# A change to a kernel

A Trainium2 kernel in raw Bass. Each change is traced through the code before it is run; then its result is given, and at the end why.

## The inputs

The reference program's inputs, by name, type and shape:

~~~text
dense_ctx: float32 [512, 16]
ids: int32 [512, 32]
tbl_0: float32 [1250, 32]
tbl_1: float32 [12500, 32]
tbl_2: float32 [125000, 32]
tbl_3: float32 [12500, 32]
tbl_4: float32 [125000, 32]
tbl_5: float32 [12500, 32]
tbl_6: float32 [12500, 32]
tbl_7: float32 [1000, 32]
tbl_8: float32 [1000, 32]
tbl_9: float32 [12500, 32]
tbl_10: float32 [1000, 32]
tbl_11: float32 [125000, 32]
tbl_12: float32 [125000, 32]
tbl_13: float32 [12500, 32]
tbl_14: float32 [125000, 32]
tbl_15: float32 [125000, 32]
tbl_16: float32 [1000, 32]
tbl_17: float32 [1000, 32]
tbl_18: float32 [12500, 32]
tbl_19: float32 [1000, 32]
tbl_20: float32 [125000, 32]
tbl_21: float32 [1250, 32]
tbl_22: float32 [1000, 32]
tbl_23: float32 [1000, 32]
tbl_24: float32 [1250, 32]
tbl_25: float32 [1250, 32]
tbl_26: float32 [1250, 32]
tbl_27: float32 [1250, 32]
tbl_28: float32 [1000, 32]
tbl_29: float32 [1250, 32]
tbl_30: float32 [1250, 32]
tbl_31: float32 [1000, 32]
W_top1: float32 [272, 512]
b_top1: float32 [512]
W_top2: float32 [512, 256]
b_top2: float32 [256]
W_top3: float32 [256, 1]
L0_rec_filter_0: float32 [1, 1024, 128]
L0_rec_filter_1: float32 [1, 4096, 128]
~~~

## The kernel

This version passes the check below. Lines that stand in the diff are not repeated here, as marked.

~~~python
from contextlib import ExitStack
import numpy as np
import concourse.bass as bass
from concourse import mybir
BATCH, FIELDS, DIM, MAPS = 512, 32, 32, 128
DENSE, HID1, HID2 = 16, 512, 256
P = 128
TILES = BATCH // P
D_GROUP = 4
GROUPS_TILE = DIM // D_GROUP
GROUPS = TILES * GROUPS_TILE
CHUNKS = GROUPS * D_GROUP
SHIFTS = FIELDS // 2
TAIL = FIELDS // 2
KQ = SHIFTS * FIELDS // P
# ... lines 16 to 23 stand in the diff
ACT_N, DVE_N = D_GROUP * ACT_C, D_GROUP * DVE_C
ACT_RING, DVE_RING, PROD_RING = 2, 4, 2 * ACT_C
# ... lines 26 to 42 stand in the diff
        def sb(name, shape, dt=f32):
            return ctx.enter_context(nc.sbuf_tensor("sb_" + name, shape, dt))
        def sem(name):
            return ctx.enter_context(nc.semaphore(name))
        ids_sb = sb("ids", [P, TILES, FIELDS], i32)
        ids_next = sb("ids_next", [P, FIELDS], i32)
        rows_next = sb("rows_next", [P, FIELDS, DIM])
# ... lines 50 to 67 stand in the diff
        c1_lo = sb("c1_lo", [P, 2, D_GROUP * P], f32r)
        w1_raw = sb("w1_raw", [P, FIELDS, MAPS])
        w1_hi = sb("w1_hi", [P, FIELDS * MAPS], f32r)
        w1_lo = sb("w1_lo", [P, FIELDS * MAPS], f32r)
        prod = sb("prod", [P, PROD_RING, BANK])
        gpair = sb("gpair", [P, 2 * BANK])
        gsum = sb("gsum", [P, D_GROUP, BANK])
        gfold = sb("gfold", [P, D_GROUP, BANK // 2])
        acc = sb("acc", [P, 2, D_GROUP, 2 * MAPS])
        c2 = sb("c2", [P, D_GROUP, MAPS])
        s1 = sb("s1", [P, TILES, D_GROUP * P])
        s2 = sb("s2", [P, TILES, D_GROUP * MAPS])
        wt1 = sb("wt1", [P, 2, HID1])
        wt1_d = sb("wt1_d", [DENSE, HID1])
        wt2 = sb("wt2", [P, HID1 // P, HID2])
        wt3 = sb("wt3", [P, HID2 // P])
        bt1 = sb("bt1", [P, HID1 // P])
        bt2 = sb("bt2", [P, HID2 // P])
        dense_sb = sb("dense", [P, TILES, DENSE])
        dense_t = sb("dense_t", [DENSE, BATCH])
        f1 = sb("f1", [P, BATCH])
        f2b = sb("f2b", [P, TILES, MAPS])
        f2 = sb("f2", [P, BATCH])
        s_half = sb("s_half", [P, 2, TILES, 2 * P])
        h1 = sb("h1", [P, HID1 // P, BATCH])
        h2 = sb("h2", [P, HID2 // P, BATCH])
        y_sb = sb("y", [1, BATCH])
        banks = [ctx.enter_context(nc.psum_tensor(f"bank{i}", [P, BANK], f32)) for i in range(8)]
# ... lines 96 to 115 stand in the diff
            sp.dma_start(ids_sb[:, :, :], ids.rearrange("(t p) f -> p t f", p=P)).then_inc(ids_in, 16)
            sp.dma_start(w1_raw[:, :, :], w1.rearrange("(h m) n -> m h n", m=MAPS)).then_inc(w1_in, 16)
            sp.dma_start(wt1[:, :, :], w_top1[0:2 * P, :].rearrange("(k p) n -> p k n", p=P)).then_inc(mlp_in, 16)
            sp.dma_start(wt1_d[:, :], w_top1[2 * P:2 * P + DENSE, :]).then_inc(mlp_in, 16)
            sp.dma_start(wt2[:, :, :], w_top2.rearrange("(k p) n -> p k n", p=P)).then_inc(mlp_in, 16)
            sp.dma_start(wt3[:, :], w_top3.rearrange("(k p) o -> p (k o)", p=P),
                         allow_slow_non_contiguous=True).then_inc(mlp_in, 16)
            sp.dma_start(bt1[:, :], b_top1.rearrange("(k p) -> p k", p=P),
                         allow_slow_non_contiguous=True).then_inc(mlp_in, 16)
# ... lines 125 to 130 stand in the diff
        @block.gpsimd
        def _(pool):
            def wait(semaphore, value):
                if not isinstance(value, int) or value > 0:
                    pool.wait_ge(semaphore, value)
            def settle():
                pool.sem_inc(settled, 1)
            def gather(src_ids, f):
                nc.gpsimd.indirect_dma_start(
                    out=rows_next[:, f, :], out_offset=None, in_=tables[f],
                    in_offset=bass.IndirectOffsetOnAxis(ap=src_ids, axis=0)).then_inc(gathered[f // F_BLOCK], 16)
            def switch_tile(t):
                for block_sem in gathered:
                    pool.wait_ge(block_sem, 16 * F_BLOCK * (t + 1))
                pool.wait_ge(xs_ready, GROUPS_TILE * t)
                pool.wait_ge(row_steps, ROW_STEPS * GROUPS_TILE * t)
                settle()
                nc.gpsimd.tensor_copy(emb[:, :, :], rows_next[:, :, :].rearrange("p f d -> p d f")).then_inc(emb_ready, 1)
                pool.wait_ge(emb_ready, t)
# ... lines 150 to 170 stand in the diff
            def add_products(g, c):
                wait(sums, SUM_N * g + 2 * c)
                if c == 0:
                    wait(folded, g)
                pool.wait_ge(products, ACT_N * g + ACT_C * (c + 1))
                both = prod[:, (c % 2) * ACT_C:(c % 2 + 1) * ACT_C, :].rearrange("p k n -> p (k n)")
                nc.gpsimd.tensor_tensor(out=gpair[:, :], in0=both[:, 0:2 * BANK], in1=both[:, 2 * BANK:4 * BANK],
                                        op=ALU.add).then_inc(sums, 1)
                pool.wait_ge(sums, SUM_N * g + 2 * c + 1)
                nc.gpsimd.tensor_tensor(out=gsum[:, c, :], in0=gpair[:, 0:BANK], in1=gpair[:, BANK:2 * BANK],
                                        op=ALU.add).then_inc(sums, 1)
            def fold(g):
                pool.wait_ge(sums, SUM_N * (g + 1))
                wait(final_steps, 3 * g)
                nc.gpsimd.tensor_tensor(out=gfold[:, :, :], in0=gsum[:, :, 0:BANK // 2], in1=gsum[:, :, BANK // 2:BANK],
                                        op=ALU.add).then_inc(folded, 1)
            nc.gpsimd.memset(ident[:, :], 0.0).then_inc(ident_steps, 1)
            pool.wait_ge(ident_steps, 1)
            nc.gpsimd.affine_select(out=ident[:, :], in_=ident[:, :], compare_op=ALU.not_equal, fill=1.0, base=0,
                                    pattern=[[-1, P]], channel_multiplier=1).then_inc(ident_steps, 1)
            pool.wait_ge(ids_in, 16)
            for f in range(FIELDS):
                gather(ids_sb[:, 0, f:f + 1], f)
            pool.wait_ge(emb_first, BLOCKS)
            stage_rows(0, 0, 0)
            stage_scalars(0, 0)
            stage_rows(1, 1, D_GROUP)
            def batch_tile(t, last):
                for j in range(GROUPS_TILE):
                    g = GROUPS_TILE * t + j
                    for c in range(D_GROUP):
                        q = D_GROUP * j + c
                        if not last:
                            if q == 0:
# ... lines 205 to 222 stand in the diff
            batch_tile(0, False)
            with pool.Fori(1, TILES - 1) as t:
                batch_tile(t, False)
# ... lines 226 to 256 stand in the diff
                    hi, lo = (x[:, parity, c * P:(c + 1) * P] for x in (c1_hi, c1_lo))
# ... lines 258 to 266 stand in the diff
                            k = ACT_C * c + ACT_BANKS.index(hq)
                            if not (first and k < ACT_RING):
                                pe.wait_ge(products, ACT_N * g + k + 1 - ACT_RING)
                            bank, full = ps_act[k % ACT_RING], act_full
                        else:
                            k = DVE_C * c + DVE_BANKS.index(hq)
                            if not (first and k < DVE_RING):
                                pe.wait_ge(stt_done, STT_N * g + H_BANK * (k + 1 - DVE_RING))
                            bank, full = ps_dve[k % DVE_RING], dve_full
                        cols = slice(hq * BANK, (hq + 1) * BANK)
                        nc.tensor.matmul(bank[:, :], hi, w1_hi[:, cols], start=True, stop=False)
                        nc.tensor.matmul(bank[:, :], hi, w1_lo[:, cols], start=False, stop=False)
                        nc.tensor.matmul(bank[:, :], lo, w1_hi[:, cols], start=False, stop=True).then_inc(full, 1)
            def turn_features(tiles):
                part = mlp_part(tiles)
                if part == 0:
                    pe.wait_ge(mlp_in, 16 * MLP_DMAS)
                else:
                    pe.wait_ge(h2_ready, HID2 // P)
                for i, t in enumerate(range(tiles.start, tiles.stop)):
                    last = nc.tensor.transpose(ps_turn[0:DENSE, i * P:(i + 1) * P], dense_sb[:, t, :], ident[:, :])
                last.then_inc(mlp_turned, 1)
                pe.wait_ge(mlp_fold, 4 * (part + 1))
                for i, t in enumerate(range(tiles.start, tiles.stop)):
                    last = nc.tensor.transpose(ps_c1[:, i * P:(i + 1) * P], f2b[:, t, :], ident[:, :])
                last.then_inc(mlp_turned, 1)
            def mlp(tiles):
                part, cols = mlp_part(tiles), slice(tiles.start * P, tiles.stop * P)
                n = cols.stop - cols.start
                pe.wait_ge(mlp_copied, 2 * (part + 1))
                for m in range(HID1 // P):
                    if m == 2:
                        pe.wait_ge(products, ACT_N * GROUPS)
                    if m == 2 and part:
                        pe.wait_ge(y_ready, part)
                    maps, bank = slice(m * P, (m + 1) * P), banks[m]
                    nc.tensor.matmul(bank[:, 0:n], wt1[:, 0, maps], f1[:, cols], start=True, stop=False)
                    nc.tensor.matmul(bank[:, 0:n], wt1[:, 1, maps], f2[:, cols], start=False, stop=False)
                    nc.tensor.matmul(bank[:, 0:n], wt1_d[:, maps], dense_t[:, cols], start=False, stop=True).then_inc(h1_full, 1)
                for m in range(HID2 // P):
                    for k in range(HID1 // P):
                        if m == 0:
                            pe.wait_ge(h1_ready, HID1 // P * part + max(k, 1) + 1)
                        last = nc.tensor.matmul(banks[m][:, 0:n], wt2[:, k, m * P:(m + 1) * P], h1[:, k, cols],
                                                start=k == 0, stop=k == HID1 // P - 1)
                    last.then_inc(h2_full, 1)
                for k in range(HID2 // P):
                    pe.wait_ge(h2_ready, HID2 // P * part + k + 1)
                    last = nc.tensor.matmul(banks[2][0:1, 0:n], wt3[:, k:k + 1], h2[:, k, cols], start=k == 0, stop=k == HID2 // P - 1)
# ... lines 316 to 365 stand in the diff
                            continue
                        i = ACT_BANKS.index(hq)
                        k = ACT_C * c + i
                        if i == 0 and (c >= 2 or not first):
                            act.wait_ge(sums, SUM_N * g + 2 * (c - 2) + 1)
                        act.wait_ge(act_full, ACT_N * g + k + 1)
                        for j in range(H_BANK):
                            h = hq * H_BANK + j
                            cols = slice(j * MAPS, (j + 1) * MAPS)
                            last_product = nc.scalar.activation(prod[:, k % PROD_RING, cols], ps_act[k % ACT_RING][:, cols],
                                                                ACT.Copy, scale=xs[:, parity, c, h:h + 1])
                        last_product.then_inc(products, 1)
            def copy_features(tiles):
                part, cols = mlp_part(tiles), slice(tiles.start * P, tiles.stop * P)
                n = cols.stop - cols.start
                act.wait_ge(mlp_turned, 2 * part + 1)
# ... lines 382 to 394 stand in the diff
                part, cols = mlp_part(tiles), slice(tiles.start * P, tiles.stop * P)
                n = cols.stop - cols.start
                if part:
                    copy_features(tiles)
                for m in range(HID1 // P):
                    act.wait_ge(h1_full, HID1 // P * part + m + 1)
                    nc.scalar.activation(h1[:, m, cols], banks[m][:, 0:n], ACT.Relu, bias=bt1[:, m:m + 1]).then_inc(h1_ready, 1)
                for m in range(HID2 // P):
                    act.wait_ge(h2_full, HID2 // P * part + m + 1)
                    nc.scalar.activation(h2[:, m, cols], banks[m][:, 0:n], ACT.Relu, bias=bt2[:, m:m + 1]).then_inc(h2_ready, 1)
                act.wait_ge(y_full, part + 1)
# ... lines 406 to 429 stand in the diff
            for i in range(BLOCKS):
                fields = slice(i * F_BLOCK, (i + 1) * F_BLOCK)
                dve.wait_ge(gathered[i], 16 * F_BLOCK)
# ... lines 433 to 442 stand in the diff
                nc.vector.scalar_tensor_tensor(out=c1_lo[:, parity, :], in0=ps_c1[:, :], scalar=0.0,
                                               in1=c1_hi[:, parity, :].bitcast(f32), op0=ALU.max,
                                               op1=ALU.subtract).then_inc(lo_ready, 1)
                dve.wait_ge(c1_free, n)
                nc.vector.scalar_tensor_tensor(out=s1[:, tile, :], in0=ps_c1[:, :], scalar=0.0, in1=s1[:, tile, :],
                                               op0=ALU.max, op1=ALU.add).then_inc(c1_free, 1)
            def finish(n, parity, tile, step):
                if step == 0:
                    dve.wait_ge(folded, n + 1)
                    nc.vector.tensor_tensor(out=acc[:, parity, :, :], in0=acc[:, parity, :, :], in1=gfold[:, :, :],
                                            op=ALU.add).then_inc(final_steps, 1)
                elif step == 1:
                    dve.wait_ge(final_steps, 3 * n + 1)
                    nc.vector.tensor_tensor(out=c2[:, :, :], in0=acc[:, parity, :, 0:MAPS],
                                            in1=acc[:, parity, :, MAPS:2 * MAPS], op=ALU.add).then_inc(final_steps, 1)
                else:
                    dve.wait_ge(final_steps, 3 * n + 2)
                    nc.vector.scalar_tensor_tensor(out=s2[:, tile, :], in0=c2[:, :, :].rearrange("p d n -> p (d n)"),
                                                   scalar=0.0, in1=s2[:, tile, :], op0=ALU.max,
                                                   op1=ALU.add).then_inc(final_steps, 1)
            def group(g, parity, tile_next, tile_before, first=False, last=False):
                dve.wait_ge(xs_ready, g + 1)
                for c in range(D_GROUP):
                    if c == D_GROUP - 1 and not first:
# ... lines 467 to 474 stand in the diff
                            fold_features(EARLY)
                        if hq in ACT_BANKS:
                            continue
                        k = DVE_C * c + DVE_BANKS.index(hq)
                        if c == 1 and not first and k > DVE_C:
                            finish(g - 1, 1 - parity, tile_before, k - DVE_C - 1)
                        dve.wait_ge(dve_full, DVE_N * g + k + 1)
                        bank = ps_dve[k % DVE_RING]
                        for j in range(H_BANK):
                            h = hq * H_BANK + j
                            half = acc[:, parity, c, (i % 2) * MAPS:(i % 2 + 1) * MAPS]
                            source = bank[:, j * MAPS:(j + 1) * MAPS]
                            x_h = xs[:, parity, c, h:h + 1]
                            if i < 2:
                                ins = nc.vector.tensor_scalar(half, source, x_h, None, ALU.mult)
                            else:
                                dve.wait_ge(stt_done, STT_N * g + H_BANK * k + j - 1)
                                ins = nc.vector.scalar_tensor_tensor(out=half, in0=source, scalar=x_h, in1=half,
                                                                     op0=ALU.mult, op1=ALU.add)
                            ins.then_inc(stt_done, 1)
                            i += 1
            def fold_features(tiles):
                part = mlp_part(tiles)
                f1_t = f1[:, :].rearrange("p (t b) -> p t b", t=TILES)
                for m, (src, dst) in enumerate(((s2, f2b[:, tiles, :]), (s1, f1_t[:, tiles, :]))):
                    nc.vector.tensor_tensor(out=s_half[:, m, tiles, :], in0=src[:, tiles, 0:2 * P],
                                            in1=src[:, tiles, 2 * P:4 * P], op=ALU.add).then_inc(mlp_fold, 1)
                    dve.wait_ge(mlp_fold, 4 * part + 2 * m + 1)
                    nc.vector.tensor_tensor(out=dst, in0=s_half[:, m, tiles, 0:P], in1=s_half[:, m, tiles, P:2 * P],
                                            op=ALU.add).then_inc(mlp_fold, 1)
            dve.wait_ge(sums_zeroed, 2)
            for kq in range(KQ):
                make_pairs(0, kq)
            low_part(0, 0, 0)
            group(0, 0, 0, 0, first=True)
            with dve.Fori(0, (GROUPS - 2) // 2) as i:
                group(2 * i + 1, 1, (i + 1) // 4, i // 4)
                group(2 * i + 2, 0, (2 * i + 3) // 8, (2 * i + 1) // 8)
            group(GROUPS - 1, 1, None, TILES - 1, last=True)
            dve.wait_ge(stt_done, STT_N * GROUPS)
            for step in range(3):
                finish(GROUPS - 1, 1, TILES - 1, step)
            dve.wait_ge(final_steps, 3 * GROUPS)
            fold_features(LATE)
def kernel(**inputs):
    import concourse.bacc as bacc
    from concourse.bass_utils import run_bass_kernel_spmd
    nc = bacc.Bacc("TRN2", target_bir_lowering=False, num_devices=1)
    h, k = np.arange(FIELDS)[None, :], np.arange(SHIFTS + 1)[:, None]
# ... lines 524 to 546 stand in the diff
~~~

## The check

Each version is built for the chip and then run in the instruction-level simulator with its race detector on. The run must end, and the outputs must be finite and agree with the reference within bounds. A version can fail by a data race, a semaphore race, a deadlock, NaN or inf, wrong values, a read of memory that it has not written, or a refusal by the build. The simulator fills memory that was never written with NaN and refuses most reads of bytes that still belong to an earlier tile.

## Change 1, to the kernel above

~~~diff
--- before.py
+++ after.py
@@ -16,8 +16,7 @@
 BANK = 512
 H_BANK = BANK // MAPS
 HQ = FIELDS // H_BANK
-LOW_ROW = 3 * FIELDS
-TAIL_ROW = 2 * FIELDS
+TAIL_ROWS = 4 * TAIL
 ACT_BANKS = (0, 2, 4, 6)
 DVE_BANKS = tuple(hq for hq in range(HQ) if hq not in ACT_BANKS)
 ACT_C, DVE_C = len(ACT_BANKS), len(DVE_BANKS)
@@ -26,17 +25,20 @@
 STT_N = DVE_N * H_BANK
 SUM_N = 2 * D_GROUP
 assert ACT_C == 4 and ACT_N % ACT_RING == 0 and DVE_N % DVE_RING == 0 and ACT_N % PROD_RING == 0
-TURN_AT = {(0, 0): 0, (0, 3): 1, (0, 6): 2, (1, 3): 3, (1, 7): 4, (2, 3): 5}
-USES = 2 + KQ
+TURN_AT = (2, 7)
+EVACUATE_AT = (3, 0)
+PAIRS_AT = {(0, 3): 0, (0, 5): 1, (0, 7): 2, (1, 3): 3}
+LOADS = 2 * (P // FIELDS)
 L1_AT = {(1, 1): 0, (1, 5): 1, (2, 1): 2, (2, 5): 3, (2, 7): 4}
 HIGH_AT, LOW_AT = (3, 0), (3, 1)
 BLOCKS = 4
 F_BLOCK = FIELDS // BLOCKS
+GATHER_CHUNKS = 22
 EARLY = slice(0, TILES - 1)
 LATE = slice(TILES - 1, TILES)
 def mlp_part(tiles):
     return 0 if tiles == EARLY else 1
-def cin_tower(nc, dense, ids, tables, w_top1, b_top1, w_top2, b_top2, w_top3, w0_a, w0_b, select, w1, out):
+def cin_tower(nc, dense, ids, tables, w_top1, b_top1, w_top2, b_top2, w_top3, w0_a, w0_b, w1, out):
     f32, f32r, i32 = mybir.dt.float32, mybir.dt.float32r, mybir.dt.int32
     ALU, ACT = mybir.AluOpType, mybir.ActivationFunctionType
     with ExitStack() as ctx:
@@ -50,18 +52,18 @@
         emb = sb("emb", [P, DIM, FIELDS])
         xs = sb("xs", [P, 2, D_GROUP, FIELDS])
         tail_raw = sb("tail_raw", [P, D_GROUP, TAIL])
-        rows = sb("rows", [P, 2, D_GROUP, P], f32r)
-        rows_t = sb("rows_t", [P, D_GROUP * P], f32r)
+        tails = sb("tails", [P, 2, D_GROUP * TAIL_ROWS], f32r)
+        tails_t = sb("tails_t", [P, 2 * P], f32r)
+        x_rows = sb("x_rows", [P, 2, P])
+        x_t = sb("x_t", [P, P])
         x_own = sb("x_own", [P, D_GROUP * P])
         pairs = sb("pairs", [P, KQ, D_GROUP * P])
-        select_raw = sb("select_raw", [P, 1 + KQ, P])
-        select_r = sb("select_r", [P, 1 + KQ, P], f32r)
         w0m = sb("w0m", [P, KQ, MAPS])
         w0m_b = sb("w0m_b", [P, KQ, MAPS])
         w0t = sb("w0t", [P, MAPS])
         w0t_b = sb("w0t_b", [P, MAPS])
         w0t_hi = sb("w0t_hi", [P, MAPS], f32r)
-        w0t_r = sb("w0t_r", [P, MAPS], f32r)
+        w0t_r = sb("w0t_r", [P, 2, MAPS], f32r)
         ident = sb("ident", [P, P])
         ident_r = sb("ident_r", [P, P], f32r)
         c1_hi = sb("c1_hi", [P, 2, D_GROUP * P], f32r)
@@ -96,20 +98,22 @@
         ps_turn, ps_c1 = banks[0], banks[1]
         ps_act, ps_dve = banks[2:2 + ACT_RING], banks[2 + ACT_RING:]
         ids_in, w0_in, w1_in, mlp_in = map(sem, ("ids_in", "w0_in", "w1_in", "mlp_in"))
-        w0_zeroed, sums_zeroed, select_in = map(sem, ("w0_zeroed", "sums_zeroed", "select_in"))
+        sums_zeroed = sem("sums_zeroed")
         ids_staged, emb_first, emb_ready, settled = map(sem, ("ids_staged", "emb_first", "emb_ready", "settled"))
         gathered = [sem(f"gathered_{i}") for i in range(BLOCKS)]
         ident_steps, ident_ready, w0_steps, w1_hi_ready, w1_lo_ready = map(sem, ("ident_steps", "ident_ready", "w0_steps", "w1_hi_ready", "w1_lo_ready"))
-        xs_ready, row_steps, pairs_ready, select_ready = map(sem, ("xs_ready", "row_steps", "pairs_ready", "select_ready"))
+        xs_ready, row_steps, pairs_ready, tail_used = map(sem, ("xs_ready", "row_steps", "pairs_ready", "tail_used"))
         turned, evacuated, l1_done = map(sem, ("turned", "evacuated", "l1_done"))
+        written, spread, sp_settled = map(sem, ("written", "spread", "sp_settled"))
         hi_ready, lo_ready, c1_free = map(sem, ("hi_ready", "lo_ready", "c1_free"))
         act_full, dve_full, products, stt_done = map(sem, ("act_full", "dve_full", "products", "stt_done"))
         sums, folded, final_steps = map(sem, ("sums", "folded", "final_steps"))
         mlp_fold, mlp_turned, mlp_copied = map(sem, ("mlp_fold", "mlp_turned", "mlp_copied"))
         h1_full, h1_ready, h2_full, h2_ready = map(sem, ("h1_full", "h1_ready", "h2_full", "h2_ready"))
         y_full, y_ready, stored = map(sem, ("y_full", "y_ready", "stored"))
-        ROW_STEPS = 5
-        W0_DMAS, MLP_DMAS = 10, 7
+        ROW_STEPS = 4
+        W0_DMAS, MLP_DMAS = 4, 7
+        turned_x = nc.dram_tensor("turned_x", (2, 2 * FIELDS, D_GROUP * P), f32).ap()
         block = ctx.enter_context(nc.Block())
         @block.sync
         def _(sp):
@@ -125,6 +129,34 @@
             sp.dma_start(bt2[:, :], b_top2.rearrange("(k p) -> p k", p=P),
                          allow_slow_non_contiguous=True).then_inc(mlp_in, 16)
             sp.dma_start(dense_sb[:, :, :], dense.rearrange("(t p) f -> p t f", p=P)).then_inc(mlp_in, 16)
+            def spread_rows(n, parity):
+                slot, row = turned_x[parity], D_GROUP * P
+                if not isinstance(n, int) or n >= 2:
+                    sp.wait_ge(spread, 16 * LOADS * (n - 1))
+                    sp.sem_inc(sp_settled, 1)
+                sp.wait_ge(evacuated, 2 * n + 1)
+                sp.sem_inc(sp_settled, 1)
+                for half in range(2):
+                    dst = bass.AP(slot.tensor, slot.offset + half * FIELDS * row, [[P, D_GROUP], [row, FIELDS], [1, P]])
+                    sp.dma_start(dst, x_t[:, :]).then_inc(written, 16)
+                sp.wait_ge(written, 32 * (n + 1))
+                sp.sem_inc(sp_settled, 1)
+                if not isinstance(n, int) or n >= 1:
+                    sp.wait_ge(pairs_ready, KQ * n)
+                    sp.sem_inc(sp_settled, 1)
+                for a in range(P // FIELDS):
+                    sp.dma_start(x_own[a * FIELDS:(a + 1) * FIELDS, :], slot[0:FIELDS, :]).then_inc(spread, 16)
+                if not isinstance(n, int) or n >= 1:
+                    sp.wait_ge(l1_done, n)
+                    sp.sem_inc(sp_settled, 1)
+                for a in range(P // FIELDS):
+                    src = bass.AP(slot.tensor, slot.offset + a * row, [[row, FIELDS], [P // FIELDS * row, KQ], [1, row]])
+                    sp.dma_start(pairs[a * FIELDS:(a + 1) * FIELDS, :, :], src).then_inc(spread, 16)
+            spread_rows(0, 0)
+            spread_rows(1, 1)
+            with sp.Fori(1, GROUPS // 2) as i:
+                spread_rows(2 * i, 0)
+                spread_rows(2 * i + 1, 1)
             sp.wait_ge(y_ready, 2)
             sp.dma_start(out.rearrange("b o -> o b"), y_sb[:, :]).then_inc(stored, 16)
             sp.wait_ge(stored, 16)
@@ -150,21 +182,17 @@
                 settle()
             def stage_rows(n, parity, d0):
                 x = emb[:, d0:d0 + D_GROUP, :]
-                x_hi = rows[:, parity, :, 0:FIELDS]
-                spread = lambda ap: ap.unsqueeze(2).to_broadcast([P, D_GROUP, 2, TAIL])
-                x_a, x_b = spread(x[:, :, 0:TAIL]), spread(x[:, :, TAIL:2 * TAIL])
-                slots = rows[:, parity, :, TAIL_ROW:P].rearrange("p d (a s h) -> p d a s h", a=2, s=2)
+                twice = lambda ap: ap.unsqueeze(2).to_broadcast([P, D_GROUP, 2, TAIL])
+                x_a, x_b = twice(x[:, :, 0:TAIL]), twice(x[:, :, TAIL:2 * TAIL])
+                slots = tails[:, parity, :].rearrange("p (d a s h) -> p d a s h", d=D_GROUP, a=2, s=2)
                 wait(row_steps, ROW_STEPS * n)
                 settle()
-                nc.gpsimd.tensor_copy(x_hi, x).then_inc(row_steps, 1)
+                nc.gpsimd.tensor_copy(x_rows[:, parity, :].rearrange("p (d f) -> p d f", d=D_GROUP), x).then_inc(row_steps, 1)
                 nc.gpsimd.tensor_tensor(out=tail_raw[:, :, :], in0=x[:, :, 0:TAIL], in1=x[:, :, TAIL:2 * TAIL],
                                         op=ALU.mult).then_inc(row_steps, 1)
                 nc.gpsimd.tensor_tensor(out=slots[:, :, :, 0, :], in0=x_a, in1=x_b, op=ALU.mult).then_inc(row_steps, 1)
-                pool.wait_ge(row_steps, ROW_STEPS * n + 1)
-                nc.gpsimd.tensor_tensor(out=rows[:, parity, :, FIELDS:2 * FIELDS], in0=x, in1=x_hi.bitcast(f32),
-                                        op=ALU.subtract).then_inc(row_steps, 1)
                 pool.wait_ge(row_steps, ROW_STEPS * n + 3)
-                nc.gpsimd.tensor_tensor(out=slots[:, :, :, 1, :], in0=spread(tail_raw[:, :, :]),
+                nc.gpsimd.tensor_tensor(out=slots[:, :, :, 1, :], in0=twice(tail_raw[:, :, :]),
                                         in1=slots[:, :, :, 0, :].bitcast(f32), op=ALU.subtract).then_inc(row_steps, 1)
             def stage_scalars(d0, parity):
                 nc.gpsimd.tensor_copy(xs[:, parity, :, :], emb[:, d0:d0 + D_GROUP, 0:FIELDS]).then_inc(xs_ready, 1)
@@ -205,18 +233,18 @@
                                 nc.gpsimd.tensor_copy(ids_next[:, :], ids_sb[:, t + 1, :]).then_inc(ids_staged, 1)
                                 pool.wait_ge(ids_staged, t + 1)
                                 settle()
-                            if q < 24:
-                                for f in range(q * FIELDS // 24, (q + 1) * FIELDS // 24):
+                            if q < GATHER_CHUNKS:
+                                for f in range(q * FIELDS // GATHER_CHUNKS, (q + 1) * FIELDS // GATHER_CHUNKS):
                                     gather(ids_next[:, f:f + 1], f)
                         if c == 1 and not (last and j == GROUPS_TILE - 1):
                             wait(products, ACT_N * g)
                             wait(stt_done, STT_N * g)
                             settle()
                             stage_scalars(D_GROUP * ((j + 1) % GROUPS_TILE), (j + 1) % 2)
-                        if c == 2 and not (last and j >= GROUPS_TILE - 2):
+                        if c == 1 and not (last and j >= GROUPS_TILE - 2):
                             if j == GROUPS_TILE - 2:
                                 switch_tile(t + 1)
-                            pool.wait_ge(turned, USES * g + 1)
+                            pool.wait_ge(turned, g + 1)
                             stage_rows(g + 2, j % 2, D_GROUP * ((j + 2) % GROUPS_TILE))
                         add_products(g, c)
                     fold(g)
@@ -226,31 +254,31 @@
             batch_tile(TILES - 1, True)
         @block.tensor
         def _(pe):
-            def turn(n, parity, u):
-                if u == 0:
-                    pe.wait_ge(pairs_ready, KQ * n)
-                    pe.wait_ge(row_steps, ROW_STEPS * (n + 1))
-                    for d in range(D_GROUP):
-                        last = nc.tensor.transpose(ps_turn[:, d * P:(d + 1) * P].bitcast(f32r), rows[:, parity, d, :], ident_r[:, :])
-                else:
-                    if u <= 2:
-                        pe.wait_ge(evacuated, 2 * n + u)
-                    else:
-                        pe.wait_ge(pairs_ready, KQ * n + u - 2)
-                    last = nc.tensor.matmul(ps_turn[:, :], select_r[:, u - 1, :], rows_t[:, :], start=True, stop=True)
+            def turn(n, parity):
+                pe.wait_ge(row_steps, ROW_STEPS * (n + 1))
+                if not isinstance(n, int) or n >= 1:
+                    pe.wait_ge(evacuated, 2 * n)
+                nc.tensor.transpose(ps_turn[:, 0:P], x_rows[:, parity, :], ident[:, :])
+                for j in range(2):
+                    last = nc.tensor.transpose(ps_turn[:, (j + 1) * P:(j + 2) * P].bitcast(f32r),
+                                               tails[:, parity, j * P:(j + 1) * P], ident_r[:, :])
                 last.then_inc(turned, 1)
             def layer1(n, step):
                 if step == 0:
-                    pe.wait_ge(evacuated, 2 * n + 1)
-                    pe.wait_ge(c1_free, n)
-                    nc.tensor.matmul(ps_c1[:, :], w0t_r[:, :], rows_t[:, :], start=True, stop=False)
+                    pe.wait_ge(evacuated, 2 * n + 2)
+                    if not isinstance(n, int) or n >= 1:
+                        pe.wait_ge(c1_free, n)
+                    by_parity = ps_c1[:, :].rearrange("p (j s b) -> p s j b", s=2, b=P)
+                    for s in range(2):
+                        last = nc.tensor.matmul(by_parity[:, s], w0t_r[:, s, :], tails_t[:, :], start=s == 0, stop=False)
+                    last.then_inc(tail_used, 1)
                 else:
                     kq = step - 1
                     pe.wait_ge(pairs_ready, KQ * n + step)
                     last = nc.tensor.matmul(ps_c1[:, :], w0m[:, kq, :], pairs[:, kq, :], start=False, stop=step == KQ)
                     if step == KQ:
                         last.then_inc(l1_done, 1)
-            def group(g, parity, first=False, last=False):
+            def group(g, parity, first=False, before_last=False, last=False):
                 pe.wait_ge(hi_ready, g + 1)
                 pe.wait_ge(lo_ready, g + 1)
                 for c in range(D_GROUP):
@@ -258,9 +286,9 @@
                     for hq in range(HQ):
                         if last and (c, hq) == (3, 0):
                             turn_features(EARLY)
+                        if (c, hq) == TURN_AT and not (last or before_last):
+                            turn(g + 2, parity)
                         if not last:
-                            if (c, hq) in TURN_AT:
-                                turn(g + 1, 1 - parity, TURN_AT[c, hq])
                             if (c, hq) in L1_AT:
                                 layer1(g + 1, L1_AT[c, hq])
                         if hq in ACT_BANKS:
@@ -316,50 +344,51 @@
                 last.then_inc(y_full, 1)
             pe.wait_ge(ident_steps, 2)
             pe.wait_ge(ident_ready, 1)
-            pe.wait_ge(select_ready, 1)
-            for u in range(USES):
-                turn(0, 0, u)
-            pe.wait_ge(w0_steps, 4)
+            turn(0, 0)
+            turn(1, 1)
+            pe.wait_ge(w0_steps, 7)
             for step in range(KQ + 1):
                 layer1(0, step)
             pe.wait_ge(w1_hi_ready, 1)
             pe.wait_ge(w1_lo_ready, 1)
             group(0, 0, first=True)
-            with pe.Fori(0, (GROUPS - 2) // 2) as i:
+            with pe.Fori(0, (GROUPS - 2) // 2 - 1) as i:
                 group(2 * i + 1, 1)
                 group(2 * i + 2, 0)
+            group(GROUPS - 3, 1)
+            group(GROUPS - 2, 0, before_last=True)
             group(GROUPS - 1, 1, last=True)
             mlp(EARLY)
             turn_features(LATE)
             mlp(LATE)
         @block.scalar
         def _(act):
-            act.dma_start(select_raw[:, :, :], select.rearrange("s p m -> p s m")).then_inc(select_in, 16)
             for src, dst in (w0_a, w0m), (w0_b, w0m_b):
                 act.dma_start(dst[:, :, :], src[0:KQ * P, :].rearrange("(k p) n -> p k n", p=P)).then_inc(w0_in, 16)
-            act.wait_ge(w0_zeroed, 2)
             for src, dst in (w0_a, w0t), (w0_b, w0t_b):
-                for row in range(TAIL_ROW, P, TAIL):
-                    act.dma_start(dst[row:row + TAIL, :], src[KQ * P:KQ * P + TAIL, :]).then_inc(w0_in, 16)
+                repeated = bass.AP(src.tensor, src.offset + KQ * P * MAPS, [[0, P // TAIL], [MAPS, TAIL], [1, MAPS]])
+                act.dma_start(dst[:, :], repeated).then_inc(w0_in, 16)
             act.wait_ge(w1_in, 16)
             nc.scalar.activation(w1_hi[:, :], w1_raw[:, :, :].rearrange("p h n -> p (h n)"), ACT.Copy).then_inc(w1_hi_ready, 1)
-            def evacuate(n, u):
-                if u == 0:
-                    act.wait_ge(l1_done, n)
-                else:
-                    act.wait_ge(pairs_ready, KQ * n)
-                act.wait_ge(turned, USES * n + u + 1)
-                nc.scalar.activation((x_own if u else rows_t)[:, :], ps_turn[:, :], ACT.Copy).then_inc(evacuated, 1)
+            def evacuate(n):
+                later = not isinstance(n, int) or n >= 1
+                act.wait_ge(turned, n + 1)
+                if later:
+                    act.wait_ge(written, 32 * n)
+                nc.scalar.activation(x_t[:, :], ps_turn[:, 0:P], ACT.Copy).then_inc(evacuated, 1)
+                if later:
+                    act.wait_ge(tail_used, n)
+                nc.scalar.activation(tails_t[:, :], ps_turn[:, P:3 * P], ACT.Copy).then_inc(evacuated, 1)
             def high_part(n, parity):
                 act.wait_ge(l1_done, n + 1)
                 nc.scalar.activation(c1_hi[:, parity, :], ps_c1[:, :], ACT.Relu).then_inc(hi_ready, 1)
-            def group(g, parity, first=False, last=False):
+            def group(g, parity, first=False, before_last=False, last=False):
                 act.wait_ge(xs_ready, g + 1)
                 for c in range(D_GROUP):
                     for hq in range(HQ):
+                        if (c, hq) == EVACUATE_AT and not (last or before_last):
+                            evacuate(g + 2)
                         if not last:
-                            if TURN_AT.get((c, hq), 2) < 2:
-                                evacuate(g + 1, TURN_AT[c, hq])
                             if (c, hq) == HIGH_AT:
                                 high_part(g + 1, 1 - parity)
                         if hq not in ACT_BANKS:
@@ -382,13 +411,15 @@
                 nc.scalar.activation(dense_t[:, cols], ps_turn[0:DENSE, 0:n], ACT.Copy).then_inc(mlp_copied, 1)
                 act.wait_ge(mlp_turned, 2 * part + 2)
                 nc.scalar.activation(f2[:, cols], ps_c1[:, 0:n], ACT.Copy).then_inc(mlp_copied, 1)
-            for u in range(2):
-                evacuate(0, u)
+            evacuate(0)
             high_part(0, 0)
+            evacuate(1)
             group(0, 0, first=True)
-            with act.Fori(0, (GROUPS - 2) // 2) as i:
+            with act.Fori(0, (GROUPS - 2) // 2 - 1) as i:
                 group(2 * i + 1, 1)
                 group(2 * i + 2, 0)
+            group(GROUPS - 3, 1)
+            group(GROUPS - 2, 0, before_last=True)
             group(GROUPS - 1, 1, last=True)
             copy_features(EARLY)
             for tiles in (EARLY, LATE):
@@ -406,24 +437,27 @@
                 nc.scalar.activation(y_sb[:, cols], banks[2][0:1, 0:n], ACT.Copy).then_inc(y_ready, 1)
         @block.vector
         def _(dve):
-            nc.vector.memset(w0t[:, :], 0.0).then_inc(w0_zeroed, 1)
-            nc.vector.memset(w0t_b[:, :], 0.0).then_inc(w0_zeroed, 1)
             nc.vector.memset(s1[:, :, :], 0.0).then_inc(sums_zeroed, 1)
             nc.vector.memset(s2[:, :, :], 0.0).then_inc(sums_zeroed, 1)
             dve.wait_ge(ident_steps, 2)
             nc.vector.tensor_copy(ident_r[:, :], ident[:, :]).then_inc(ident_ready, 1)
-            dve.wait_ge(select_in, 16)
-            nc.vector.tensor_copy(select_r[:, :, :], select_raw[:, :, :]).then_inc(select_ready, 1)
             dve.wait_ge(w0_in, 16 * W0_DMAS)
             nc.vector.memset(w0m_b[0:FIELDS, 0, :], 0.0).then_inc(w0_steps, 1)
             nc.vector.tensor_tensor(out=w0t[:, :], in0=w0t[:, :], in1=w0t_b[:, :], op=ALU.add).then_inc(w0_steps, 1)
             dve.wait_ge(w0_steps, 2)
             nc.vector.tensor_tensor(out=w0m[:, :, :], in0=w0m[:, :, :], in1=w0m_b[:, :, :], op=ALU.add)
             nc.vector.tensor_copy(w0t_hi[:, :], w0t[:, :])
-            nc.vector.tensor_copy(w0t_r[:, :], w0t[:, :]).then_inc(w0_steps, 1)
+            dve.wait_ge(sums_zeroed, 1)
+            nc.vector.tensor_copy(w0t_r[:, :, :].rearrange("p s m -> p (s m)"), s1[:, 0, 0:2 * MAPS]).then_inc(w0_steps, 1)
             dve.wait_ge(w0_steps, 3)
-            nc.vector.tensor_tensor(out=w0t_r[LOW_ROW:P, :], in0=w0t[LOW_ROW:P, :], in1=w0t_hi[LOW_ROW:P, :].bitcast(f32),
-                                    op=ALU.subtract).then_inc(w0_steps, 1)
+            for s in range(2):
+                rows = slice(s * TAIL_ROWS, (s + 1) * TAIL_ROWS)
+                nc.vector.tensor_copy(w0t_r[rows, s, :], w0t[rows, :]).then_inc(w0_steps, 1)
+            dve.wait_ge(w0_steps, 5)
+            for s in range(2):
+                rows = slice(s * TAIL_ROWS + TAIL_ROWS // 2, (s + 1) * TAIL_ROWS)
+                nc.vector.tensor_tensor(out=w0t_r[rows, s, :], in0=w0t[rows, :], in1=w0t_hi[rows, :].bitcast(f32),
+                                        op=ALU.subtract).then_inc(w0_steps, 1)
             dve.wait_ge(w1_hi_ready, 1)
             nc.vector.tensor_tensor(out=w1_lo[:, :], in0=w1_raw[:, :, :].rearrange("p h n -> p (h n)"),
                                     in1=w1_hi[:, :].bitcast(f32), op=ALU.subtract).then_inc(w1_lo_ready, 1)
@@ -433,10 +467,8 @@
                 nc.vector.tensor_copy(emb[:, :, fields], rows_next[:, fields, :].rearrange("p f d -> p d f")).then_inc(emb_first, 1)
             def make_pairs(n, kq):
                 if kq == 0:
-                    dve.wait_ge(l1_done, n)
-                    dve.wait_ge(evacuated, 2 * (n + 1))
-                dve.wait_ge(turned, USES * n + kq + 3)
-                nc.vector.tensor_tensor(out=pairs[:, kq, :], in0=ps_turn[:, :], in1=x_own[:, :],
+                    dve.wait_ge(spread, 16 * LOADS * (n + 1))
+                nc.vector.tensor_tensor(out=pairs[:, kq, :], in0=pairs[:, kq, :], in1=x_own[:, :],
                                         op=ALU.mult).then_inc(pairs_ready, 1)
             def low_part(n, parity, tile):
                 dve.wait_ge(hi_ready, n + 1)
@@ -467,8 +499,8 @@
                         dve.wait_ge(final_steps, 3 * g)
                     i = 0
                     for hq in range(HQ):
-                        if TURN_AT.get((c, hq), 0) >= 2 and not last:
-                            make_pairs(g + 1, TURN_AT[c, hq] - 2)
+                        if (c, hq) in PAIRS_AT and not last:
+                            make_pairs(g + 1, PAIRS_AT[c, hq])
                         if (c, hq) == LOW_AT and not last:
                             low_part(g + 1, 1 - parity, tile_next)
                         if last and (c, hq) == (2, 0):
@@ -524,23 +556,17 @@
     other = (h + k) % FIELDS
     rows_a = (h * FIELDS + other).reshape(-1)[:SHIFTS * FIELDS + TAIL]
     rows_b = (other * FIELDS + h).reshape(-1)[:SHIFTS * FIELDS + TAIL]
-    select = np.zeros((1 + KQ, P, KQ, FIELDS), np.float32)
-    for s in range(1 + KQ):
-        for a in range(P // FIELDS):
-            for b in range(FIELDS):
-                f = b if s == 0 else other[(s - 1) * (P // FIELDS) + a, b]
-                select[s, [f, FIELDS + f], a, b] = 1.0
     filter_0 = np.asarray(inputs["L0_rec_filter_0"])[0]
     arrays = {"dense_ctx": inputs["dense_ctx"], "ids": inputs["ids"]}
     arrays |= {f"tbl_{f}": inputs[f"tbl_{f}"] for f in range(FIELDS)}
     arrays |= {name: inputs[name] for name in ("W_top1", "b_top1", "W_top2", "b_top2", "W_top3")}
     arrays |= {"w0_a": filter_0[rows_a], "w0_b": filter_0[rows_b],
-               "select": select.reshape(1 + KQ, P, P), "w1": np.asarray(inputs["L0_rec_filter_1"])[0]}
+               "w1": np.asarray(inputs["L0_rec_filter_1"])[0]}
     arrays = {name: np.ascontiguousarray(a) for name, a in arrays.items()}
     ap = {name: nc.dram_tensor(name, a.shape, mybir.dt.from_np(a.dtype), kind="ExternalInput").ap()
           for name, a in arrays.items()}
     y = nc.dram_tensor("y", (BATCH, 1), mybir.dt.float32, kind="ExternalOutput").ap()
     cin_tower(nc, ap["dense_ctx"], ap["ids"], [ap[f"tbl_{f}"] for f in range(FIELDS)], ap["W_top1"], ap["b_top1"],
-              ap["W_top2"], ap["b_top2"], ap["W_top3"], ap["w0_a"], ap["w0_b"], ap["select"], ap["w1"], y)
+              ap["W_top2"], ap["b_top2"], ap["W_top3"], ap["w0_a"], ap["w0_b"], ap["w1"], y)
     r = run_bass_kernel_spmd(nc, [arrays], core_ids=[0])
     return r.results[0]["y"]
~~~

### Trace

**Step 1: hunks in order.**
- Constants: LOW_ROW, TAIL_ROW and USES go. TAIL_ROWS = 64, TURN_AT, EVACUATE_AT, PAIRS_AT, LOADS = 8 and GATHER_CHUNKS = 22 come in.
- Buffers: `rows`, `rows_t`, `select_raw`, `select_r` go. `tails`, `tails_t`, `x_rows`, `x_t` come in, and `w0t_r` gains an axis of 2.
- Semaphores: w0_zeroed, select_in, select_ready go. tail_used, written, spread, sp_settled come in. ROW_STEPS = 4, W0_DMAS = 4, DRAM scratch `turned_x`.
- SP: `spread_rows` bounces `x_t` through DRAM into `x_own` and `pairs`.
- Pool: `stage_rows` is rebuilt and moved from c == 2 to c == 1; gathers in 22 chunks.
- PE: one `turn` per group, two groups ahead; layer1 step 0 split in two matmuls; loop peeled.
- ACT: weight DMAs and `evacuate` changed, loop peeled.
- DVE: new `w0t_r` construction, in-place `make_pairs`.
- Host: `select` removed.

**Step 2: space.** Removed per partition: select 2 × 2560 B, rows 4096 B, rows_t 2048 B. Added: tails 2048, tails_t 1024, x_rows 1024, x_t 512, w0t_r 512. SBUF use shrinks.

**Step 3: does the bounce address the right fields?** `x_rows` is (d f), so `x_t` partition is 32d + f. `dst` is `[[P, D_GROUP], [row, FIELDS], [1, P]]`, walking d, f, b, with row = 512: field f lands on row f, column 128d + b. The second half lands on rows 32..63. The pairs source for copy a reads row a + h + 4·kq, at most 3 + 31 + 12 = 46 < 64, all written. Host rows are `(h + k) % FIELDS` with k = 4·kq + a, partition 32a + h. `x_own` partition 32a + h holds field h. The product matches `w0m`.

**Step 4: operand shapes.** `x_t` is [128,128] against a [4,32,128] destination; `repeated` is [8,16,128] against [128,128]; `by_parity[:, s]` is [128,2,128] against a 256-column moving operand. Element counts agree in each. The SBUF side keeps its partitions in dim 0, which is the form the Trainium skill's DMA page asks for, with the blocking on the DRAM side. Whether the builder demands equal ranks is not visible, so this stays a small residual risk.

**Step 5: tail weights.** `tails` columns are 64d + 32a + 16s + h. Transpose j covers d = 2j, 2j+1, so tails_t partition = 64(d%2) + 32a + 16s + h and column 128j + b. `w0t_r[:, s, :]` must be nonzero only on rows 64s..64s+63, with the high part in the first 32 and the low part in the next 32. DVE: memset and add give w0_steps 2, the zero copy 3 (after `sums_zeroed` 1, posted by the s1 memset, first on that queue), two copies 4 and 5, two subtracts 6 and 7. PE waits 7. The subtract rows start at 32 and 96, and both inputs share the start partition, so the quadrant hazard is absent. `w0t` is now fully written by a DMA of 8 × 16 partitions, so the dropped memsets and the w0_zeroed wait are not needed; w0_in needs 2 + 2 = 4 DMAs.

**Step 6: accumulation.** `start=s == 0, stop=False`: the s = 0 matmul writes columns of even d and clears the whole bank's written bits. The s = 1 matmul, start False, finds its columns clear and overwrites. The four pair matmuls then add over all 512 columns. The Trainium skill's PSUM page allows exactly this for disjoint columns. No stale sum survives.

**Step 7: bank 0 traffic.** turn(n) waits `evacuated` 2n, both copies of n−1. evacuate(n) waits turned n+1. DVE no longer reads bank 0. PE's layer1(31, 0) waits evacuated 64 before `turn_features(EARLY)` reuses the bank. Ordered.

**Step 8: can round n−1's increments meet SP's wait for round n−2?** At n = 2 the wait is `spread` ≥ 128 while rounds 0 and 1 make 256. Round 1's first load follows `sp.wait_ge(pairs_ready, KQ * n)`, value 4, and make_pairs(0, 0) itself waited spread ≥ 128. Round 0 was thus complete before any round 1 increment was issued. The same holds at n = 17 (wait 2048, round 16 gated by pairs_ready 64) and n = 31. `written` is drained to 32(n+1) each round.

**Step 9: reuse of x_t, x_own, pairs, tails_t.** evacuate(n) waits written 32n before overwriting x_t. x_own loads wait pairs_ready 4n, so make_pairs(n−1) has read it. pairs loads wait l1_done n, after the last matmul. Slot writes wait for round n−2's loads. tails_t is rewritten after `tail_used` n, posted by the second matmul of layer1(n−1, 0). All are closed by these waits.

**Step 10: start-up.** ACT evacuate(0) gives evacuated 2; PE turn(1) proceeds; SP round 0 waits 1, writes, loads; DVE make_pairs(0); PE layer1(0); high_part(0); then evacuate(1) needs turned 2, written 32, tail_used 1, all reachable. PE turn(0) needs row_steps 4, from Pool after emb_first, which DVE posts before make_pairs. SP round 1 waits evacuated 3, then pairs_ready 4 and l1_done 1. No cycle.

**Step 11: middle group g = 15.** DVE at (0,3) needs spread 128·17 = 2176: SP round 16 needs evacuated 33 (ACT group 14), pairs_ready 64 and l1_done 16 (group 14). PE (1,1) needs evacuated 34, also group 14. PE (2,7) turn(17) needs row_steps 72, from Pool group 15 c == 1, which needs turned 16 and add_products(15, 0) before it, so ACT's c = 0. ACT (3,0) evacuate(17) needs turned 18, written 544 from round 16, tail_used 17 from PE (1,1). high_part(16) follows and needs l1_done 17, posted at PE (2,7) after the turn. PE's own act matmul at c = 3, hq = 0 needs products of k = 10, which ACT did before (3,0). It progresses.

**Step 12: Pool at the tile switch.** At j = 6, c = 1, q = 25; gathers end at q = 21, so `gathered` can be met. stage_scalars precedes it in the same c and reads the old `emb` for j = 7, bringing xs_ready to 8(t+1), the awaited value; row_steps is 32(t+1) after staging group 8t+7. `x_rows[:, parity]` is overwritten after turned g+1. The lo step waits 4n+3, covering tail_raw and the high slots.

**Step 13: last trips.** PE and ACT loops run i = 0..13, groups 1..28, then 29, 30 with `before_last`, 31. turn and evacuate run through 31 in group 29. SP runs rounds 0, 1, then 2..31. Pool stages through 31. Counts agree, and nothing waits for a group 32.

**Step 14: weighing.** No ordering or value fault was found. The riskiest new access is the overwriting of `x_own` and `pairs` by DMA, closed by `sp.wait_ge(pairs_ready, KQ * n)` and `sp.wait_ge(l1_done, n)`. What remains is a builder refusal over the reshaped operands of step 4. The forecast is a pass.

Verdict before the run: it passes the check (chance of passing: 80 in 100).

### Result

The version passed the check.

## Why change 1 passed

A near version failed with a data race:

~~~text
PsumBankConflict: PSUM bank conflict (core 0): PE WRITE(bank1) and the earlier PE WRITE(bank1) both use PSUM bank 1, partitions 0-31, and nothing orders them: the earlier instruction is PE instruction #7 and engine PE is only synchronized with PE instructions through #3. PSUM collision: two Tensor Engine matmuls from different row tiles (stationary operands at SBUF partitions 0 and 64, tiling mode 64x128) write the same PSUM bank quadrant (partitions 0-127 and 0-127) without ordering. The PE array runs different row tiles of one tiling mode concurrently; on trn2 this is NRT error 1004 (PSUM_COLLISION) at 4 or more fp32 columns per matmul and silently wrong sums at 1-2 columns.
[cut]
~~~

From that version to this one:

~~~diff
--- before.py
+++ after.py
@@ -64,5 +64,5 @@
         w0t_b = sb("w0t_b", [P, MAPS])
         w0t_hi = sb("w0t_hi", [P, MAPS], f32r)
-        w0t_r = sb("w0t_r", [P, MAPS], f32r)
+        w0t_r = sb("w0t_r", [P, 2, MAPS], f32r)
         ident = sb("ident", [P, P])
         ident_r = sb("ident_r", [P, P], f32r)
@@ -271,6 +271,5 @@
                     by_parity = ps_c1[:, :].rearrange("p (j s b) -> p s j b", s=2, b=P)
                     for s in range(2):
-                        rows = slice(s * TAIL_ROWS, (s + 1) * TAIL_ROWS)
-                        last = nc.tensor.matmul(by_parity[:, s], w0t_r[rows, :], tails_t[rows, :], start=s == 0, stop=False)
+                        last = nc.tensor.matmul(by_parity[:, s], w0t_r[:, s, :], tails_t[:, :], start=s == 0, stop=False)
                     last.then_inc(tail_used, 1)
                 else:
@@ -348,5 +347,5 @@
             turn(0, 0)
             turn(1, 1)
-            pe.wait_ge(w0_steps, 5)
+            pe.wait_ge(w0_steps, 7)
             for step in range(KQ + 1):
                 layer1(0, step)
@@ -449,9 +448,14 @@
             nc.vector.tensor_tensor(out=w0m[:, :, :], in0=w0m[:, :, :], in1=w0m_b[:, :, :], op=ALU.add)
             nc.vector.tensor_copy(w0t_hi[:, :], w0t[:, :])
-            nc.vector.tensor_copy(w0t_r[:, :], w0t[:, :]).then_inc(w0_steps, 1)
+            dve.wait_ge(sums_zeroed, 1)
+            nc.vector.tensor_copy(w0t_r[:, :, :].rearrange("p s m -> p (s m)"), s1[:, 0, 0:2 * MAPS]).then_inc(w0_steps, 1)
             dve.wait_ge(w0_steps, 3)
-            for row in range(TAIL_ROWS // 2, P, TAIL_ROWS):
-                rows = slice(row, row + TAIL_ROWS // 2)
-                nc.vector.tensor_tensor(out=w0t_r[rows, :], in0=w0t[rows, :], in1=w0t_hi[rows, :].bitcast(f32),
+            for s in range(2):
+                rows = slice(s * TAIL_ROWS, (s + 1) * TAIL_ROWS)
+                nc.vector.tensor_copy(w0t_r[rows, s, :], w0t[rows, :]).then_inc(w0_steps, 1)
+            dve.wait_ge(w0_steps, 5)
+            for s in range(2):
+                rows = slice(s * TAIL_ROWS + TAIL_ROWS // 2, (s + 1) * TAIL_ROWS)
+                nc.vector.tensor_tensor(out=w0t_r[rows, s, :], in0=w0t[rows, :], in1=w0t_hi[rows, :].bitcast(f32),
                                         op=ALU.subtract).then_inc(w0_steps, 1)
             dve.wait_ge(w1_hi_ready, 1)
~~~

The tightest place is layer 1's tail. Each half of `tails_t` (partitions 0-63 and 64-127) holds one parity of d, and both halves' results go to `ps_c1`, which is bank 1.

The near version sliced the contraction: `w0t_r[rows, :], tails_t[rows, :]`, with rows from 0 and then from 64. The message names these two row tiles, "stationary operands at SBUF partitions 0 and 64, tiling mode 64x128", both writing bank 1 with nothing ordering them. The PE array runs different row tiles concurrently, so queue order does not protect the bank. The rule stands in the message and on the PSUM page of the Trainium skill.

This version contracts over all 128 partitions: `nc.tensor.matmul(by_parity[:, s], w0t_r[:, s, :], tails_t[:, :], start=s == 0, stop=False)`. Both matmuls then use one full row tile and land in issue order.

The other half's rows must contribute zero. That is done by the copy of `s1[:, 0, 0:2 * MAPS]` into all of `w0t_r`, gated by `dve.wait_ge(sums_zeroed, 1)`, then by copies of only rows 64s to 64s+63 and subtracts on the upper 32 of each. The PE wait rises from 5 to 7 for the two added increments.

On a chip. No chip run of this version is shown, and a pass in the simulator leaves that open.

The trace in hindsight. The forecast was right. Steps 5 and 6 carry the value side: zeroed foreign rows, w0_steps 7, and disjoint columns under one `start`. Neither asks about row tiles, so the ordering of two PE writes into bank 1, the risk the near run shows, was never closed, and step 14 names the DMA overwrites as riskiest instead.

Step 10 holds on a recount: evacuate(1) follows high_part(0) on ACT, and turned 2, written 32 and tail_used 1 are all reachable. 

The pass settles the doubt of step 4: the builder took the reshaped operands.

To carry over. When a matmul is split by contraction rows into one PSUM bank, check the start partitions of its stationary operands: different row tiles of one tiling mode need ordering, or separate banks or quadrants, while zero-padded weights over all 128 partitions keep one row tile.
